# A change to a kernel

A Trainium2 kernel in raw Bass. Each change is traced through the code before it is run; then its result is given, and at the end why.

## The inputs

From the reference program:

~~~python
kernel_name = 'mk_early_fusion_d1_tok_img1024_r4_d589b7'
~~~

The reference program's inputs, by name, type and shape:

~~~text
x: float32 [32, 96, 96, 3]
txt: float32 [32, 128, 256]
L0_tok_W: float32 [256, 768]
L0_tok_b: float32 [256]
L0_attn_W_Q: float32 [256, 256]
L0_attn_W_K: float32 [256, 256]
L0_attn_W_V: float32 [256, 256]
L0_ffn_g_info: float32 [12, 2, 256]
L0_ffn_W_qkv: float32 [256, 768]
L0_ffn_W_proj: float32 [256, 256]
L0_ffn_b_proj: float32 [256]
~~~

## The kernel

This version passes the check below. Parts that the changes do not touch are left out, as marked.

~~~python
from contextlib import ExitStack
import concourse.bass as bass
from concourse import mybir
F32 = mybir.dt.float32
F16 = mybir.dt.float16
ALU = mybir.AluOpType
ACT = mybir.ActivationFunctionType
AX_X = mybir.AxisListType.X
B, D = 32, 256
NTOK, NTXT = 36, 128
T = NTOK + NTXT
PATCH = 768
H, DH, REG = 16, 16, 5
P = 128
TAIL = T - P
GAP = 64
PT = GAP + TAIL
NPAIR = B // 2
TQ = T + REG
QTAIL = TQ - P
KC = D // P
NE = B * NTOK // P
KE = PATCH // P
# ... lines 24 to 30 left out
C_ID, C_M0, C_MT, C_BB, C_OB = 0, 128, 256, 420, 548
C_REGBIG, C_NREG, C_REG, C_HALF = 612, 653, 694, 735
C_END = 737
def need(eng, sem, count):
    if not isinstance(count, int) or count > 0:
        eng.wait_ge(sem, count)
def upto(count, most):
    return min(count, most) if isinstance(count, int) else count
# ... lines 39 to 44 stand in the diff
                    emit(n, n % unroll, n // unroll)
            else:
                emit(t * unroll + (u - lag), (u - lag) % unroll, t + (u - lag) // unroll)
    for step in range(first, loop_from):
        one(step, None, 0)
    with eng.Fori(loop_from // unroll, loop_to // unroll) as t:
        for u in range(unroll):
            one(None, t, u)
    for step in range(loop_to, last):
        one(step, None, 0)
def fusion_program(nc, xt, txt, w_tok, b_tok, a_wqt, a_wkt, a_wv, f_wqkv, f_wqt, f_g, f_wp, f_bp, consts, consts16, out):
    scratch = {
        "h_tok": nc.dram_tensor("h_tok", (B * NTOK, D), F32).ap(),
        "q": nc.dram_tensor("q_split", (H, 2, DH, B, TQ), F16).ap(),
        "k": nc.dram_tensor("k_split", (H, 2, DH, B, T), F16).ap(),
        "sim": nc.dram_tensor("sim_parts", (2, H, B * T), F32).ap(),
        "cls": nc.dram_tensor("class_rows", (4, B * T), F16).ap(),
    }
    with ExitStack() as whole:
        def sb(name, shape, dt=F32, ctx=whole):
            return ctx.enter_context(nc.sbuf_tensor(name, shape, dt))
        con = sb("con", [P, C_END])
        ident16 = sb("ident16", [P, P], F16)
        h0 = sb("h0", [P, B, D])
        ht = sb("ht", [P, NPAIR, D])
        x2t = sb("x2t", [P, KC, B * T])
        wv2 = sb("wv2", [P, KC, D])
        wp = sb("wp", [P, KC, D])
        bp = sb("bp", [P, D])
        ident = con[:, C_ID:C_ID + P]
# ... lines 75 to 77 left out
def first_phase(nc, keep, scratch, xt, txt, w_tok, b_tok, a_wqt, a_wkt, a_wv, f_wqkv, f_wqt, f_g, f_wp, f_bp, consts):
    con, ident16, ident, h0, ht, x2t, wv2, wp, bp = keep
    with ExitStack() as ctx:
        def sb(name, shape, dt=F32):
            return ctx.enter_context(nc.sbuf_tensor(name, shape, dt))
        def sem(name):
            return ctx.enter_context(nc.semaphore(name))
        wt = sb("wt", [P, KE, D])
        bt = sb("bt", [P, D])
        wqt, wkt, wv = (sb(n, [P, KC, D]) for n in ("wqt", "wkt", "wv"))
        wqk = sb("wqk", [P, KC, D])
        wqk2 = sb("wqk2", [P, KC, 2 * D])
        wqt2 = sb("wqt2", [P, KC, D])
        gcol = sb("gcol", [P, KC])
        gsq = sb("gsq", [P, KC])
        gss = sb("gss", [P, KC])
        grn = sb("grn", [P, KC])
        gn = sb("gn", [P, KC])
        gblk = sb("gblk", [P, KC, H])
        wg = sb("wg", [P, KC, 32])
        mhalf = sb("mhalf", [P, 3])
        xi = [sb(f"xi{j}", [P, KE, P]) for j in range(3)]
        he = [sb(f"he{j}", [P, D]) for j in range(3)]
        st1, st2 = sb("st1", [P, 3, 6]), sb("st2", [P, 3, 6])
        mv1, mv2 = sb("mv1", [P, 3, 2]), sb("mv2", [P, 3, 2])
        ve1, ve2 = sb("ve1", [P, 3]), sb("ve2", [P, 3])
        rs1, rs2 = sb("rs1", [P, 3]), sb("rs2", [P, 3])
# ... lines 105 to 120 left out
            return ctx.enter_context(nc.psum_tensor(name, shape, F32))
        pT = ps("pT", [P, 2, 512])
        pP = ps("pP", [P, 2, 512])
# ... lines 124 to 130 stand in the diff
                 "wg_done wg_ready id16_ready st1_done mv1_done ve1_done rs1_done x1_ready t1_done x1t_ready qt_done qt_ready "
                 "v_done v_ready s_done sm_done nm_ready p_ready sum_added rsum_ready pt_done pts_ready pv_done h1_done "
                 "st2_done mv2_done ve2_done rs2_done x2_ready t2_done x2t_ready q_done q_hi q_lo q_dup k_done k_hi k_lo "
                 "sim_done sim_evac dve_turn pool_turn sp_turn").split()
        s = {n: sem(n) for n in names}
        st_he = [sem(f"st_he{j}") for j in range(3)]
# ... lines 137 to 172 stand in the diff
                        sp.dma_start(h0[NTOK:P, bass.ds(n * 2 + b, 1), :],
                                     txt[bass.ds(n * 2 + b, 1), 0:P - NTOK, :].rearrange("b t d -> t b d")).then_inc(ld_h[k], 16)
                        sp.dma_start(ht[GAP * b:GAP * b + TAIL, bass.ds(n, 1), :],
                                     txt[bass.ds(n * 2 + b, 1), P - NTOK:NTXT, :].rearrange("b t d -> t b d")).then_inc(ld_h[k], 16)
                def store_q(n, k, half):
                    sp.wait_ge(s["q_dup"], 2 * n + 2)
                    for i, src in enumerate((qh, ql)):
                        for c in range(KC):
                            dst = scratch["q"][c * 8:c * 8 + 8, i, :, :, :].rearrange("h d b t -> h d (b t)")
                            sp.dma_start(dst[:, :, bass.ds(n * 2 * TQ, 2 * TQ)],
                                         src[k][:, c, :, :].rearrange("p b t -> p (b t)")).then_inc(st_q[k], 16)
                def store_k(n, k, half):
                    sp.wait_ge(s["k_lo"], n + 1)
                    for i, src in enumerate((kh, kl)):
                        for c in range(KC):
                            dst = scratch["k"][c * 8:c * 8 + 8, i, :, :, :].rearrange("h d b t -> h d (b t)")
                            sp.dma_start(dst[:, :, bass.ds(n * 2 * T, 2 * T)], src[k][:, c, :]).then_inc(st_k[k], 16)
                def store_sim(n, k, half):
                    sp.wait_ge(s["sim_evac"], n + 1)
                    sp.sem_inc(s["sp_turn"], 1)
# ... lines 193 to 199 stand in the diff
                    sp.wait_ge(st_k[j], 64 * NPAIR // 2)
                    sp.wait_ge(st_s[j], 32 * NPAIR // 2)
            @block.gpsimd
            def _(pool):
                for i, (t, value) in enumerate(((ht[32:64, :, :], 0.0), (p2[:, P:P + PT], 0.0), (mx[96:P, :], 0.0),
                                                (mv1[96:P, :, :], 0.0), (mv2[96:P, :, :], 0.0), (su[:, :], 1.0),
# ... lines 206 to 214 stand in the diff
                        pool.sem_inc(s["pool_turn"], 1)
                        pool.tensor_scalar(ve[:, :], mv[:, :, 1], EPS, 1.0, ALU.add, ALU.mult).then_inc(s[f"ve{i}_done"], 1)
                        pool.wait_ge(s[f"ve{i}_done"], n + 1)
                        pool.tensor_tensor(rs[:, :], ve[:, :], mhalf[:, :], ALU.pow).then_inc(s[f"rs{i}_done"], 1)
                        pool.wait_ge(s[f"rs{i}_done"], n + 1)
                    return emit
                def register_copies(n, k, half):
                    pool.wait_ge(s["q_lo"], n + 1)
                    pool.sem_inc(s["pool_turn"], 1)
                    for i, t in enumerate((qh[k], ql[k])):
                        t3 = t[:, :, :, :].rearrange("p c b t -> p (c b) t")
# ... lines 226 to 260 stand in the diff
                            w = PT if j == 2 else P
                            mm = pe.transpose(pT[:, c, j * P:j * P + w], x[0:w, j, c * P:(c + 1) * P], ident[0:w, 0:w])
                    mm.then_inc(s[done], 1)
                def t1(n, k, half):
                    pe.wait_ge(s["x1_ready"], 3 * n + 3)
                    need(pe, s["x2t_ready"], (n - 2) * 2)
                    transpose_in(x1, "t1_done")
                def t2(n, k, half):
                    pe.wait_ge(s["x2_ready"], 3 * n + 3)
                    need(pe, s["x1t_ready"], upto((n + 3) * 2, 2 * NPAIR))
# ... lines 271 to 276 stand in the diff
                                           x1t[k][:, c, :, :].rearrange("p b t -> p (b t)"), start=(c == 0), stop=(c == KC - 1))
                    mm.then_inc(s["qt_done"], 1)
                def rows_by(lhs, rhs, done):
                    for b in range(2):
                        for c in range(KC):
                            pe.matmul(pV[:, 0, b * D:(b + 1) * D], lhs(b, c, 0, P), rhs(c), start=(c == 0), stop=(c == KC - 1))
                    for b in range(2):
                        w = GAP if b == 0 else TAIL
                        for c in range(KC):
                            mm = pe.matmul(pV[GAP * b:GAP * b + w, 1, 0:D], lhs(b, c, P, w), rhs(c), start=(c == 0), stop=(c == KC - 1))
# ... lines 287 to 292 stand in the diff
                def scores(n, k, half):
                    pe.wait_ge(s["qt_ready"], n + 1)
                    need(pe, s["sm_done"], 3 * n)
                    flat = x1t[k][:, :, :, :].rearrange("p c b t -> p c (b t)")
                    for b in range(2):
                        for c in range(KC):
                            pe.matmul(pS[:, b * P:(b + 1) * P], qt[:, c, b * T:b * T + P], flat[:, c, b * T:b * T + P],
                                      start=(c == 0), stop=(c == KC - 1))
                    for b in range(2):
                        w = GAP if b == 0 else TAIL
                        for c in range(KC):
                            mm = pe.matmul(pS[GAP * b:GAP * b + w, 2 * P:2 * P + T], qt[:, c, b * T + P:b * T + P + w],
                                           flat[:, c, b * T:b * T + T], start=(c == 0), stop=(c == KC - 1))
                    mm.then_inc(s["s_done"], 1)
# ... lines 307 to 312 stand in the diff
                    pe.transpose(pR[0:PT, 2 * P + PT:2 * P + 2 * PT], p2[0:PT, P:P + PT], ident[0:PT, 0:PT]).then_inc(s["pt_done"], 1)
                def context(n, k, half):
                    pe.wait_ge(s["pts_ready"], (n + 1) * 2)
                    need(pe, s["v_ready"], upto((n + 2) * 2, 2 * NPAIR))
                    for b in range(2):
                        pe.matmul(pV[:, 0, b * D:(b + 1) * D], pts[:, b * P:(b + 1) * P], v0[k][:, b, :], start=True, stop=True)
                    for b in range(2):
                        w = GAP if b == 0 else TAIL
                        pe.matmul(pV[GAP * b:GAP * b + w, 1, 0:D], pts[:, 2 * P + GAP * b:2 * P + GAP * b + w], v0[k][:, b, :],
                                  start=True, stop=False, skip_group_check=True)
                    pe.matmul(pV[0:PT, 1, 0:D], ptt[0:PT, :], vt[k][0:PT, :], start=False, stop=True,
                              skip_group_check=True).then_inc(s["pv_done"], 1)
                def qk_columns(n, col, done):
                    for m in range(KC):
                        for c in range(KC):
                            mm = pe.matmul(pP[:, m, 0:2 * T], wqk2[:, c, col + m * P:col + (m + 1) * P],
                                           x2t[:, c, bass.ds(n * 2 * T, 2 * T)], start=(c == 0), stop=(c == KC - 1))
# ... lines 330 to 335 stand in the diff
                    pe.wait_ge(s["q_lo"], n + 1)
                    qk_columns(n, D, "k_done")
                def simparts(n, k, half):
                    pe.wait_ge(s["q_hi"], 2 * n + 2)
                    need(pe, s["pts_ready"], upto((n + 2) * 2, 2 * NPAIR))
                    for c in range(KC):
                        pe.matmul(pR[32:64, 0:2 * T], con[:, C_OB + 32 * c:C_OB + 32 * c + 32], qsq[:, c, :],
                                  start=(c == 0), stop=(c == KC - 1), skip_group_check=True)
# ... lines 344 to 356 stand in the diff
                    for b in range(2):
                        nc.scalar.activation(p0[:, b, :], sm[:, b * P:(b + 1) * P], ACT.Exp, bias=nm[:, b:b + 1],
                                             accum_out=su[:, b:b + 1]).then_inc(s["p_ready"], 1)
# ... lines 360 to 365 left out
                def qt_copy(n, k, half):
                    act.wait_ge(s["qt_done"], n + 1)
                    need(act, s["s_done"], n)
                    nc.scalar.activation(qt[:, :, :], pP[:, :, 0:2 * T], ACT.Copy).then_inc(s["qt_ready"], 1)
                def v_copy(n, k, half):
                    act.wait_ge(s["v_done"], n + 1)
                    nc.scalar.activation(v0[k][:, :, :].rearrange("p b d -> p (b d)"), pV[:, 0, :], ACT.Copy).then_inc(s["v_ready"], 1)
                    nc.scalar.activation(vt[k][0:PT, :], pV[0:PT, 1, 0:D], ACT.Copy).then_inc(s["v_ready"], 1)
                def x1t_copy(n, k, half):
                    act.wait_ge(s["t1_done"], n + 1)
                    need(act, s["s_done"], n - 1)
                    nc.scalar.activation(x1t[k][:, :, :, 0:P], pT[:, :, 0:2 * P].rearrange("p c (b t) -> p c b t", b=2),
                                         ACT.Copy).then_inc(s["x1t_ready"], 1)
                    nc.scalar.activation(x1t[k][:, :, :, P:T],
                                         pT[:, :, 2 * P:3 * P].rearrange("p c (b t) -> p c b t", b=2)[:, :, :, 0:TAIL],
                                         ACT.Copy).then_inc(s["x1t_ready"], 1)
                def q_high(n, k, half):
                    act.wait_ge(s["q_done"], n + 1)
                    need(act, st_q[k], half * 64)
                    need(act, s["sim_done"], n)
                    q4 = pP[:, :, 0:2 * T].rearrange("p c (b t) -> p c b t", b=2)
                    nc.scalar.activation(qsq[:, :, :], pP[:, :, 0:2 * T], ACT.Square).then_inc(s["q_hi"], 1)
                    nc.scalar.activation(qh[k][:, :, :, 0:T], q4, ACT.Copy, scale=0.25).then_inc(s["q_hi"], 1)
                def k_high(n, k, half):
                    act.wait_ge(s["k_done"], n + 1)
                    need(act, st_k[k], half * 64)
                    nc.scalar.activation(kh[k][:, :, :], pP[:, :, 0:2 * T], ACT.Copy).then_inc(s["k_hi"], 1)
                def sim_copy(n, k, half):
# ... lines 394 to 423 stand in the diff
                def width(j):
                    return PT if j == 2 else P
# ... lines 426 to 433 left out
                def normalise(n, x, mv, rs, ready):
                    for j in range(3):
                        w = width(j)
                        dve.tensor_scalar(x[0:w, j, :], rows(n, j), mv[0:w, j, 0:1], rs[0:w, j:j + 1],
                                          ALU.subtract, ALU.mult).then_inc(s[ready], 1)
                def stats1(n, k, half):
                    dve.wait_ge(ld_h[k], half * 96 + 96)
                    stats(n, st1, mv1, 1)
                def norm1(n, k, half):
                    dve.wait_ge(s["rs1_done"], n + 1)
                    need(dve, s["t1_done"], n)
                    normalise(n, x1, mv1, rs1, "x1_ready")
                def masks(n, k, half):
                    dve.wait_ge(s["s_done"], n + 1)
                    need(dve, s["p_ready"], 5 * n)
# ... lines 449 to 454 left out
                    dve.tensor_scalar(nm[:, :], mx[:, :], -1.0, None, ALU.mult).then_inc(s["nm_ready"], 1)
                def sums(n, k, half):
# ... lines 457 to 460 left out
                def pts_copy(n, k, half):
                    dve.wait_ge(s["pt_done"], n + 1)
                    need(dve, s["pv_done"], n)
                    dve.tensor_copy(pts[:, :], pR[:, 0:2 * P + PT]).then_inc(s["pts_ready"], 1)
                    dve.tensor_copy(ptt[0:PT, :], pR[0:PT, 2 * P + PT:2 * P + 2 * PT]).then_inc(s["pts_ready"], 1)
                def h1_stats2(n, k, half):
                    dve.wait_ge(s["pv_done"], n + 1)
                    dve.wait_ge(s["rsum_ready"], n + 1)
                    for j in range(3):
                        r = width(j)
                        src = pV[:, 0, j * D:(j + 1) * D] if j < 2 else pV[0:PT, 1, 0:D]
                        dve.scalar_tensor_tensor(out=rows(n, j), in0=src, scalar=rsum[0:r, j:j + 1], in1=rows(n, j),
                                                 op0=ALU.mult, op1=ALU.add).then_inc(s["h1_done"], 1)
                    dve.wait_ge(s["h1_done"], 3 * n + 3)
                    stats(n, st2, mv2, 2)
                def norm2(n, k, half):
                    dve.wait_ge(s["rs2_done"], n + 1)
                    need(dve, s["t2_done"], n)
                    normalise(n, x2, mv2, rs2, "x2_ready")
                def x2t_copy(n, k, half):
# ... lines 481 to 485 left out
                def q_low(n, k, half):
                    dve.wait_ge(s["q_hi"], 2 * n + 2)
                    q4 = pP[:, :, 0:2 * T].rearrange("p c (b t) -> p c b t", b=2)
                    dve.scalar_tensor_tensor(out=ql[k][:, :, :, 0:T], in0=q4, scalar=0.25, in1=qh[k][:, :, :, 0:T],
                                             op0=ALU.mult, op1=ALU.subtract).then_inc(s["q_lo"], 1)
# ... lines 491 to 497 stand in the diff
    con, ident16, ident, h0, ht, x2t, wv2, wp, bp = keep
    with ExitStack() as ctx:
        def sb(name, shape, dt=F32):
            return ctx.enter_context(nc.sbuf_tensor(name, shape, dt))
        def sem(name):
            return ctx.enter_context(nc.semaphore(name))
        def ps(name, shape):
            return ctx.enter_context(nc.psum_tensor(name, shape, F32))
        QW = H * TQ + 32
        qs = [sb(f"qs{j}", [P, QW], F16) for j in range(4)]
        ks = [sb(f"ks{j}", [P, H, KPAD], F16) for j in range(4)]
# ... lines 509 to 512 left out
        em = sb("em", [P, H, TQ])
        et = sb("et", [P, H // 2, TQ])
        xc = [sb(f"xc{j}", [P, KC, 2 * T]) for j in range(2)]
        vm = [sb(f"vm{j}", [P, H, 32]) for j in range(4)]
        vt = [sb(f"vt2_{j}", [P, H, 32]) for j in range(4)]
        os_ = sb("os", [P, 4, TQ])
        rd = sb("rd", [P, 2, H])
# ... lines 520 to 541 left out
        s = {n: sem(n) for n in names}
        ld_set = sem("ld_set")
        ld_sim, nrm_ready, class_step, ext_t, ext_b, st_class = (sem(m) for m in (
            "ld_sim", "nrm_ready", "class_step", "ext_transposed", "range_spread", "st_class"))
        ld_stack = [sem(f"ld_stack{j}") for j in range(4)]
        ld_shift = [sem(f"ld_shift{j}") for j in range(4)]
        ld_xc = [sem(f"ld_xc{j}") for j in range(2)]
        st_out = [sem(f"st_out{j}") for j in range(2)]
# ... lines 550 to 555 left out
        DVE_SETUP = 2 * 5
        LOOP = (8, 32)
        NSTEP = 36
        def tiles(group):
# ... lines 560 to 569 left out
        with nc.Block() as block:
            @block.gpsimd
            def _(pool):
# ... lines 573 to 579 left out
                for i, (t, value) in enumerate(blank):
                    pool.memset(t, value).then_inc(s["set_up"], 1)
                    pool.wait_ge(s["set_up"], i + 1)
# ... lines 583 to 594 left out
            def _(sp):
                for i, dst in enumerate((sq, num)):
                    sp.dma_start(dst.rearrange("p (h t) -> p h t", h=H),
                                 scratch["sim"][i, :, :].rearrange("h (p t) -> p h t", t=QUARTER)).then_inc(ld_sim, 16)
                def load_features(n, k):
                    q3 = qs[k][:, 0:H * TQ].rearrange("p (h t) -> p h t", h=H)
                    for r in range(2):
                        sp.dma_start(q3[32 * r:32 * r + 32, :, :],
                                     scratch["q"][:, :, :, bass.ds(n, 1), :].rearrange("h k d b t -> (k d) h (b t)")).then_inc(ld_stack[k], 16)
                    sp.dma_start(ks[k][0:32, :, 0:T],
                                 scratch["k"][:, :, :, bass.ds(n, 1), :].rearrange("h k d b t -> (k d) h (b t)")).then_inc(ld_stack[k], 16)
                    for r, i in ((32, 1), (48, 0)):
                        sp.dma_start(ks[k][r:r + 16, :, 0:T],
                                     scratch["k"][:, i, :, bass.ds(n, 1), :].rearrange("h d b t -> d h (b t)")).then_inc(ld_stack[k], 16)
                def load_classes(n, k):
                    q3 = qs[k][:, 0:H * TQ].rearrange("p (h t) -> p h t", h=H)
                    for i, dst in enumerate((q3[64:66, :, 0:T], ks[k][64:66, :, 0:T])):
                        row = scratch["cls"][2 * i:2 * i + 2, bass.ds(n * T, T)].rearrange("r (a t) -> r a t", a=1)
                        sp.dma_start(dst, row.broadcast_to([2, H, T])).then_inc(ld_stack[k], 16)
                def load_stack(n, k, half):
                    need(sp, s["b_done"], NG * (n - 3))
                    load_features(n, k)
                    load_classes(n, k)
                def load_xc(n, k, half):
# ... lines 619 to 621 left out
                    need(sp, s["v_done"], 3 * (p - 1))
                    sp.dma_start(xc[k // 2][:, :, :], x2t[:, :, bass.ds(p * 2 * T, 2 * T)]).then_inc(ld_xc[k // 2], 16)
                def load_shift(n, k, half):
                    sp.wait_ge(s["mt_evac"], 2 * n + 2)
                    q3 = qs[k][:, 0:H * TQ].rearrange("p (h t) -> p h t", h=H)
                    q4 = qs[k][:, 0:H * TQ].rearrange("p (g e t) -> p g e t", e=2, t=TQ)
# ... lines 628 to 638 left out
                        sp.dma_start(out[bass.ds(p * 2 + b, 1), P:T, :].rearrange("b t d -> t (b d)"),
                                     ot[pp][GAP * b:GAP * b + TAIL, 2, :]).then_inc(st_out[pp], 16)
                for n in range(3):
# ... lines 642 to 656 stand in the diff
                for j in range(2):
                    sp.wait_ge(st_out[j], 48 * NPAIR // 2)
            @block.tensor
            def _(pe):
                pe.wait_ge(class_step, 8)
                pe.transpose(p_ext[0:2, 0:P], ext[:, :], ident).then_inc(ext_t, 1)
# ... lines 663 to 665 left out
                pe.wait_ge(s["set_up"], SETUP)
                pe.wait_ge(s["dve_set_up"], DVE_SETUP)
                def logits(pD, group, n, k, rows, shifted):
                    for h, at, slot in tiles(group):
# ... lines 670 to 677 left out
                        mm = pe.matmul(pD[at:at + m, slot * w:(slot + 1) * w], lhs, rhs, start=True, stop=True)
                    return mm
# ... lines 680 to 693 left out
                def pv_group(a):
                    def emit(n, k, half):
# ... lines 696 to 704 left out
                        for q in range(4):
                            h = 4 * a + q
                            dst = pO[32 * q:32 * q + 32, a // 2, (a % 2) * TQ:(a % 2 + 1) * TQ]
                            mm = pe.matmul(dst, vt[k][:, h, :], et[:, h // 2, :], start=False, stop=True, skip_group_check=True)
                        mm.then_inc(s["pv_done"], 1)
                    return emit
                def max_rows(n, k, half):
# ... lines 712 to 717 left out
                    pe.transpose(pM16[0:8, P:2 * P], mh[k % 2][:, 16:24], ident16[:, :]).then_inc(s["mt_done"], 1)
                def c1_first(n, k, half):
# ... lines 720 to 722 left out
                    else:
                        pe.wait_ge(s["v_ready"], upto(6 * (pair_of(n, half, k) + 2), 6 * NPAIR))
                    need(pe, s["of_copied"], n)
                    for a in range(4):
                        mm = pe.transpose(pX[:, 0, a * P:(a + 1) * P], os_[:, a, 0:P], ident)
                    mm.then_inc(s["c1_done"], 1)
                def c1_tail(n, k, half):
                    pe.wait_ge(s["mt_evac"], upto(2 * n + 6, 2 * B))
                    pe.sem_inc(s["pe_turn"], 1)
                    for a in range(4):
                        mm = pe.transpose(pX[0:QTAIL, 1, a * P:(a + 1) * P], os_[:, a, P:TQ], ident)
                    mm.then_inc(s["c1_done"], 1)
                def c2(n, k, half):
                    pe.wait_ge(s["on_ready"], 2 * n + 2)
                    for c in range(KC):
                        pe.transpose(pX[:, 0, c * TQ:c * TQ + P], on[:, 0, c * P:(c + 1) * P], ident)
                        mm = pe.transpose(pX[:, 0, c * TQ + P:(c + 1) * TQ], on[0:QTAIL, 1, c * P:(c + 1) * P], ident[0:QTAIL, 0:QTAIL])
                    mm.then_inc(s["c2_done"], 1)
                def rows_of(part, lhs, w_, done):
                    for b in range(2) if part == 0 else (part - 1,):
                        w, t, at = (GAP if b == 0 else TAIL, P, GAP * b) if part == 0 else (P, 0, 0)
                        dst = pX[at:at + w, 1, 0:D] if part == 0 else pX[:, 0, b * D:(b + 1) * D]
                        for c in range(KC):
                            mm = pe.matmul(dst, lhs(b, c, t, w), w_[:, c, :], start=(c == 0), stop=(c == KC - 1))
                    mm.then_inc(s[done], 1)
                def vproj(part):
# ... lines 749 to 774 left out
            def _(act):
                act.wait_ge(ld_sim, 32)
                nc.scalar.activation(nrm, sq, ACT.Sqrt).then_inc(nrm_ready, 1)
                act.wait_ge(s["set_up"], SETUP)
                act.wait_ge(class_step, CLASS_STEPS)
                def mt_copy(n, k, half):
# ... lines 781 to 783 left out
                    nc.scalar.activation(mr[k % 2][:, :], pM16[0:16, 0:P], ACT.Copy).then_inc(s["mt_evac"], 1)
                    nc.scalar.activation(mrt[k % 2][:, :], pM16[0:8, P:2 * P], ACT.Copy).then_inc(s["mt_evac"], 1)
                def os_copy(i):
                    def emit(n, k, half):
                        act.wait_ge(s["pv_done"], 4 * n + 2 * i + 2)
                        need(act, s["c1_done"], 2 * n)
                        nc.scalar.activation(os_[:, 2 * i:2 * i + 2, :].rearrange("p a t -> p (a t)"), pO[:, i, 0:2 * TQ],
                                             ACT.Copy).then_inc(s["os_ready"], 1)
                    return emit
                def of_copy(n, k, half):
                    act.wait_ge(s["c2_done"], n + 1)
                    nc.scalar.activation(of[k % 2][:, 0:KC * TQ], pX[:, 0, 0:KC * TQ], ACT.Copy).then_inc(s["of_copied"], 1)
                def v_tails(n, k, half):
# ... lines 797 to 799 left out
                    need(act, s["pv_done"], 4 * (n - 2))
                    for b in range(2):
                        src = pX[GAP * b:GAP * b + TAIL, 1, 0:D].rearrange("p (g e d) -> p g e d", e=2, d=DH)
                        dst = vt[k + b][:, :, 0:16].rearrange("p (g e) d -> p g e d", e=2)
                        for e in range(2):
                            nc.scalar.activation(dst[GAP * e:GAP * e + TAIL, :, e, :], src[:, :, e, :], ACT.Copy).then_inc(s["v_ready"], 1)
                def v_first(n, k, half):
# ... lines 807 to 809 left out
                    for b in range(2):
                        nc.scalar.activation(vm[k + b][:, :, 0:16], pX[:, 0, b * D:(b + 1) * D].rearrange("p (h d) -> p h d", h=H),
                                             ACT.Copy).then_inc(s["v_ready"], 1)
                def e_group(i):
                    tail, g = GROUPS[i]
                    def emit(n, k, half):
                        act.wait_ge(s["b_done"], NG * n + i + 1)
                        need(act, s["pv_done"], 4 * (n - 1) + i // 3 + 1)
                        dst = (et if tail else em)[:, 2 * g:2 * g + 2, :].rearrange("p a t -> p (a t)")
                        nc.scalar.activation(dst, pB[i % 2][:, 0:2 * TQ], ACT.Exp).then_inc(s["e_ready"], 1)
                    return emit
                between = {0: [(3, B, os_copy(1))], 1: [(1, B, mt_copy)], 7: [(3, B, of_copy), (2, B, os_copy(0))], 9: [(1, B, v_tails)],
                           11: [(1, B, v_first)]}
# ... lines 823 to 831 stand in the diff
                    chain[0] += 1
                    dve.wait_ge(class_step, chain[0])
                step(dve.memset(ones2[:, :], 1.0))
                dve.wait_ge(nrm_ready, 1)
                step(dve.reciprocal(rec, nrm))
                step(dve.scalar_tensor_tensor(out=cos, in0=num, scalar=1.0 / H, in1=rec, op0=ALU.mult, op1=ALU.mult))
                step(dve.tensor_reduce(sim[:, :], cos.rearrange("p (h t) -> p t h", h=H), AX_X, ALU.add))
                step(dve.tensor_scalar(nsim[:, :], sim[:, :], -1.0, None, ALU.mult))
                big = con[:, C_REGBIG:C_REGBIG + QUARTER]
                step(dve.tensor_tensor_reduce(junk[:, 0, :], nsim[:, :], big, 1.0, -3e38, ALU.subtract, ALU.max, ext[:, 0:1]))
                step(dve.tensor_tensor_reduce(junk[:, 1, :], sim[:, :], big, 1.0, -3e38, ALU.subtract, ALU.max, ext[:, 1:2]))
                step(dve.memset(cls[:, :, :], 0.0))
                dve.wait_ge(ext_t, 1)
                step(dve.tensor_reduce(g2[:, :], p_ext[0:2, 0:P], AX_X, ALU.max))
                step(dve.tensor_scalar(gd[:, :], ident[0:2, 0:2], g2[:, 0:1], None, ALU.mult))
                dve.wait_ge(ext_b, 1)
                step(dve.tensor_copy(rng[:, :], p_rng[:, 0:2]))
                step(dve.tensor_tensor(dd[:, 0:1], rng[:, 0:1], rng[:, 1:2], ALU.add))
                step(dve.tensor_scalar(dd[:, 1:2], dd[:, 0:1], 0.9, None, ALU.mult))
                step(dve.tensor_scalar(pos[:, :], sim[:, :], rng[:, 0:1], dd[:, 1:2], ALU.add, ALU.is_gt))
                nreg = con[:, C_NREG:C_NREG + QUARTER]
                reg = con[:, C_REG:C_REG + QUARTER]
                step(dve.tensor_tensor(ca[:, :], pos[:, :], nreg, ALU.mult))
                step(dve.scalar_tensor_tensor(out=cn[:, :], in0=ca[:, :], scalar=-1.0, in1=nreg, op0=ALU.mult, op1=ALU.add))
                step(dve.tensor_scalar(cls[:, 3, :], ca[:, :], -CLASS, None, ALU.mult))
                step(dve.tensor_tensor(ca[:, :], ca[:, :], reg, ALU.add))
# ... lines 858 to 863 stand in the diff
                        dve.wait_ge(s["a_done"], NG * n + i + 1)
                        c0 = 16 + 2 * g if tail else 2 * g
                        dve.tensor_reduce(mx[k % 2][:, c0:c0 + 2], pA[i % 2][:, 0:2 * T].rearrange("p (a t) -> p a t", t=T),
                                          AX_X, ALU.max).then_inc(s["a_max"], 1)
                    return emit
                def negate(n, k, half):
                    dve.wait_ge(s["a_max"], NG * n + NG)
                    need(dve, s["mt_done"], n - 1)
                    dve.tensor_scalar(mh[k % 2][:, :], mx[k % 2][:, :], -1.0, -CLASS, ALU.mult, ALU.max).then_inc(s["mh_ready"], 1)
# ... lines 873 to 879 left out
                def norm(i):
                    def emit(n, k, half):
                        r = QTAIL if i else P
                        dve.wait_ge(s["rd_ready"], 2 * n + 1 + i)
                        need(dve, s["c2_done"], n)
                        t4 = pX[0:r, i, :].rearrange("p (h e) -> p h e", e=32)
                        dve.scalar_tensor_tensor(out=on[0:r, i, :].rearrange("p (h d) -> p h d", h=H), in0=t4[:, :, 0:16],
                                                 scalar=con[0:r, C_HALF + i:C_HALF + i + 1],
                                                 in1=rd[0:r, i, :].rearrange("p (h a) -> p h a", a=1).broadcast_to([r, H, DH]),
                                                 op0=ALU.mult, op1=ALU.mult).then_inc(s["on_ready"], 1)
# ... lines 890 to 964 left out
~~~

## The check

Each version is built for the chip and then run in the instruction-level simulator with its race detector on. The run must end, and the outputs must be finite and agree with the reference within bounds. A version can fail by a data race, a semaphore race, a deadlock, NaN or inf, wrong values, a read of memory that it has not written, or a refusal by the build. The simulator fills memory that was never written with NaN and refuses most reads of bytes that still belong to an earlier tile.

## Change 1, to the kernel above

~~~diff
--- before.py
+++ after.py
@@ -39,6 +39,8 @@
 def run_steps(eng, stages, first, loop_from, loop_to, last, unroll):
     def one(step, t, u):
         for lag, total, emit in stages:
+            if t is not None and lag + total <= loop_from:
+                continue
             if t is None:
                 n = step - lag
                 if 0 <= n < total:
@@ -124,7 +126,7 @@
         pV = ps("pV", [P, 2, 512])
         pS = ps("pS", [P, 512])
         pR = ps("pR", [P, 512])
-        ld_w0, ld_w1, ld_w2 = sem("ld_w0"), sem("ld_w1"), sem("ld_w2")
+        ld_wt, ld_w0, ld_w1, ld_w2, ld_w3 = (sem(m) for m in ("ld_wt", "ld_w0", "ld_w1", "ld_w2", "ld_w3"))
         ld_xi = [sem(f"ld_xi{j}") for j in range(3)]
         ld_h = [sem(f"ld_h{j}") for j in range(2)]
         names = ("cleared e_done e_evac wqk_done wqk_ready gsq_ready gss_done gss_ready grn_ready gn_ready gblk_ready "
@@ -137,36 +139,44 @@
         st_q = [sem(f"st_q{j}") for j in range(2)]
         st_k = [sem(f"st_k{j}") for j in range(2)]
         st_s = [sem(f"st_s{j}") for j in range(2)]
+        EARLY = 3
         NS = 20
         LOOP = (6, 16)
         with nc.Block() as block:
             @block.sync
             def _(sp):
-                sp.dma_start(wt[:, :, :], w_tok).then_inc(ld_w0, 16)
+                def load_patches(n):
+                    sp.dma_start(xi[n % 3][:, :, :], xt[:, n, :, :]).then_inc(ld_xi[n % 3], 16)
+                sp.dma_start(wt[:, 0:KE // 2, :], w_tok[:, 0:KE // 2, :]).then_inc(ld_wt, 16)
+                load_patches(0)
+                sp.dma_start(wt[:, KE // 2:KE, :], w_tok[:, KE // 2:KE, :]).then_inc(ld_w0, 16)
+                load_patches(1)
                 sp.dma_start(bt[:, :], b_tok.broadcast_to([P, D])).then_inc(ld_w0, 16)
                 sp.dma_start(con[:, :], consts).then_inc(ld_w0, 16)
-                for j in range(3):
-                    sp.dma_start(xi[j][:, :, :], xt[:, j, :, :]).then_inc(ld_xi[j], 16)
+                load_patches(2)
                 for dst, src in ((wqt, a_wqt), (wkt, a_wkt), (wv, a_wv)):
                     sp.dma_start(dst[:, :, :], src).then_inc(ld_w1, 16)
-                sp.dma_start(wqk2[:, :, :], f_wqkv[:, :, 0:2 * D]).then_inc(ld_w2, 16)
-                sp.dma_start(wv2[:, :, :], f_wqkv[:, :, 2 * D:3 * D]).then_inc(ld_w2, 16)
+                sp.dma_start(gcol[:, :], f_g).then_inc(ld_w2, 16)
                 sp.dma_start(wqt2[:, :, :], f_wqt).then_inc(ld_w2, 16)
-                sp.dma_start(gcol[:, :], f_g).then_inc(ld_w2, 16)
-                sp.dma_start(wp[:, :, :], f_wp).then_inc(ld_w2, 16)
-                sp.dma_start(bp[:, :], f_bp.broadcast_to([P, D])).then_inc(ld_w2, 16)
-                for g in range(NE // 3):
-                    for j in range(3):
-                        n = 3 * g + j
-                        sp.wait_ge(s["e_evac"], n + 1)
-                        sp.dma_start(scratch["h_tok"][n * P:(n + 1) * P, :], he[j][:, :]).then_inc(st_he[j], 16)
-                        if n + 3 < NE:
-                            sp.dma_start(xi[j][:, :, :], xt[:, n + 3, :, :]).then_inc(ld_xi[j], 16)
-                for j in range(3):
-                    sp.wait_ge(st_he[j], 16 * NE // 3)
-                sp.wait_ge(s["cleared"], 1)
+                def embedded(n, k, half):
+                    sp.wait_ge(s["e_evac"], n + 1)
+                    sp.dma_start(scratch["h_tok"][n * P:(n + 1) * P, :], he[n % 3][:, :]).then_inc(st_he[n % 3], 16)
+                    if n + 3 < NE:
+                        load_patches(n + 3)
+                def late_weights(n, k, half):
+                    sp.dma_start(wqk2[:, :, :], f_wqkv[:, :, 0:2 * D]).then_inc(ld_w3, 16)
+                    sp.dma_start(wv2[:, :, :], f_wqkv[:, :, 2 * D:3 * D]).then_inc(ld_w3, 16)
+                    sp.dma_start(wp[:, :, :], f_wp).then_inc(ld_w3, 16)
+                    sp.dma_start(bp[:, :], f_bp.broadcast_to([P, D])).then_inc(ld_w3, 16)
+                for n in range(EARLY):
+                    embedded(n, 0, 0)
                 def load_h(n, k, half):
                     need(sp, s["st1_done"], (n - 1) * 3)
+                    if isinstance(n, int) and n == 0:
+                        sp.wait_ge(s["cleared"], 1)
+                    tiles = -(-(n + 1) * 2 * NTOK // P) if isinstance(n, int) and n < 7 else NE
+                    for j in range(3):
+                        need(sp, st_he[j], 16 * ((tiles + 2 - j) // 3))
                     for b in range(2):
                         tok = scratch["h_tok"][bass.ds(n * 2 * NTOK + b * NTOK, NTOK), :]
                         sp.dma_start(h0[0:NTOK, bass.ds(n * 2 + b, 1), :], tok).then_inc(ld_h[k], 16)
@@ -193,7 +203,8 @@
                     for i in range(2):
                         sp.dma_start(scratch["sim"][i, :, bass.ds(n * 2 * T, 2 * T)],
                                      ss[k][32 * (1 - i):32 * (1 - i) + H, :]).then_inc(st_s[k], 16)
-                run_steps(sp, [(-1, NPAIR, load_h), (4, NPAIR, store_q), (4, NPAIR, store_k), (4, NPAIR, store_sim)],
+                run_steps(sp, [(-1, NPAIR, load_h), (-EARLY, NE, lambda n, k, half: embedded(n, k, half) if n >= EARLY else None),
+                               (0, 1, late_weights), (4, NPAIR, store_q), (4, NPAIR, store_k), (4, NPAIR, store_sim)],
                           -1, 6, 14, NS, 2)
                 for j in range(2):
                     sp.wait_ge(st_q[j], 64 * NPAIR // 2)
@@ -206,9 +217,10 @@
                                                 (mhalf[:, :], -0.5), (wg[:, :, :], 0.0))):
                     pool.memset(t, value).then_inc(s["cleared"], 1)
                     pool.wait_ge(s["cleared"], i + 1)
-                pool.wait_ge(s["gss_ready"], 1)
-                pool.tensor_tensor(grn[:, :], gss[:, :], mhalf[:, 0:KC], ALU.pow).then_inc(s["grn_ready"], 1)
-                pool.wait_ge(s["grn_ready"], 1)
+                def weights(n, k, half):
+                    pool.wait_ge(s["gss_ready"], 1)
+                    pool.tensor_tensor(grn[:, :], gss[:, :], mhalf[:, 0:KC], ALU.pow).then_inc(s["grn_ready"], 1)
+                    pool.wait_ge(s["grn_ready"], 1)
                 def rstd(mv, ve, rs, i):
                     def emit(n, k, half):
                         pool.wait_ge(s[f"mv{i}_done"], (n + 1) * 3)
@@ -226,35 +238,40 @@
                         pool.tensor_copy(t3[:, :, T:TQ], t3[:, :, 0:REG]).then_inc(s["q_dup"], 1)
                         pool.wait_ge(s["q_dup"], 2 * n + i + 1)
                         pool.sem_inc(s["pool_turn"], 1)
-                run_steps(pool, [(4, NPAIR, register_copies), (0, NPAIR, rstd(mv1, ve1, rs1, 1)), (3, NPAIR, rstd(mv2, ve2, rs2, 2))],
+                run_steps(pool, [(1, 1, weights), (4, NPAIR, register_copies), (0, NPAIR, rstd(mv1, ve1, rs1, 1)), (3, NPAIR, rstd(mv2, ve2, rs2, 2))],
                           0, 6, 16, NS, 2)
             @block.tensor
             def _(pe):
-                pe.wait_ge(ld_w0, 48)
-                for n in range(NE):
+                def embed(n, k, half):
+                    step = n - EARLY
                     pe.wait_ge(ld_xi[n % 3], 16 * (n // 3 + 1))
-                    if n >= 2:
-                        pe.wait_ge(s["e_evac"], n - 1)
+                    need(pe, s["e_evac"], n - 1)
+                    if step >= 0:
+                        need(pe, s["qt_ready"], step - 2)
+                        need(pe, s["k_lo"], step - 4)
                     for c in range(KE):
+                        if n == 0 and c in (0, KE // 2):
+                            pe.wait_ge(ld_w0 if c else ld_wt, 48 if c else 16)
                         mm = pe.matmul(pP[:, n % 2, 0:D], xi[n % 3][:, c, :], wt[:, c, :], start=(c == 0), stop=(c == KE - 1))
                     mm.then_inc(s["e_done"], 1)
-                pe.wait_ge(ld_w1, 48)
-                for i in range(KC):
-                    for c in range(KC):
-                        mm = pe.matmul(pV[:, 0, i * D:(i + 1) * D], wqt[:, c, i * P:(i + 1) * P], wkt[:, c, :],
-                                       start=(c == 0), stop=(c == KC - 1))
-                mm.then_inc(s["wqk_done"], 1)
-                pe.wait_ge(s["gsq_ready"], 1)
-                pe.matmul(pR[:, 0:KC], con[:, C_BB:C_BB + P], gsq[:, :], start=True, stop=True).then_inc(s["gss_done"], 1)
-                pe.wait_ge(s["gblk_ready"], KC)
-                for i in range(KC):
-                    for c in range(KC):
-                        mm = pe.matmul(pS[:, i * H:(i + 1) * H], wqt2[:, c, i * P:(i + 1) * P], gblk[:, c, :],
-                                       start=(c == 0), stop=(c == KC - 1))
-                mm.then_inc(s["wg_done"], 1)
-                pe.wait_ge(s["wqk_ready"], 1)
-                pe.wait_ge(s["wg_ready"], 1)
-                pe.wait_ge(s["e_evac"], NE)
+                def weights(n, k, half):
+                    pe.wait_ge(ld_w1, 48)
+                    for i in range(KC):
+                        for c in range(KC):
+                            mm = pe.matmul(pV[:, 0, i * D:(i + 1) * D], wqt[:, c, i * P:(i + 1) * P], wkt[:, c, :],
+                                           start=(c == 0), stop=(c == KC - 1))
+                    mm.then_inc(s["wqk_done"], 1)
+                    pe.wait_ge(s["gsq_ready"], 1)
+                    pe.matmul(pR[:, 0:KC], con[:, C_BB:C_BB + P], gsq[:, :], start=True, stop=True).then_inc(s["gss_done"], 1)
+                def weights_g(n, k, half):
+                    pe.wait_ge(s["gblk_ready"], KC)
+                    for i in range(KC):
+                        for c in range(KC):
+                            mm = pe.matmul(pR[:, i * H:(i + 1) * H], wqt2[:, c, i * P:(i + 1) * P], gblk[:, c, :],
+                                           start=(c == 0), stop=(c == KC - 1))
+                    mm.then_inc(s["wg_done"], 1)
+                for n in range(EARLY):
+                    embed(n, 0, 0)
                 def transpose_in(x, done):
                     for c in range(KC):
                         for j in range(3):
@@ -271,6 +288,8 @@
                     transpose_in(x2, "t2_done")
                 def qproj(n, k, half):
                     need(pe, s["k_lo"], n - 2)
+                    if isinstance(n, int) and n + 2 + EARLY < NE:
+                        pe.wait_ge(s["e_evac"], n + 3 + EARLY)
                     for m in range(KC):
                         for c in range(KC):
                             mm = pe.matmul(pP[:, m, 0:2 * T], wqk[:, c, m * P:(m + 1) * P],
@@ -287,6 +306,8 @@
                     mm.then_inc(s[done], 1)
                 def vproj(n, k, half):
                     pe.wait_ge(s["x1t_ready"], (n + 1) * 2)
+                    if isinstance(n, int) and n == 0:
+                        pe.wait_ge(s["wqk_ready"], 1)
                     need(pe, s["h1_done"], (n - 1) * 3)
                     flat = x1t[k][:, :, :, :].rearrange("p c b t -> p c (b t)")
                     rows_by(lambda b, c, t, w: flat[:, c, b * T + t:b * T + t + w], lambda c: wv[:, c, :], "v_done")
@@ -307,6 +328,8 @@
                 def ptrans(n, k, half):
                     pe.wait_ge(s["p_ready"], 5 * n + 5)
                     need(pe, s["sim_evac"], n - 1)
+                    if isinstance(n, int) and n == 0:
+                        pe.wait_ge(s["wg_ready"], 1)
                     for b in range(2):
                         pe.transpose(pR[:, b * P:(b + 1) * P], p0[:, b, :], ident)
                     pe.transpose(pR[:, 2 * P:2 * P + PT], p2[0:PT, 0:P], ident[0:PT, 0:PT])
@@ -330,6 +353,8 @@
                     mm.then_inc(s[done], 1)
                 def qcols(n, k, half):
                     pe.wait_ge(s["x2t_ready"], (n + 1) * 2)
+                    if isinstance(n, int) and n == 0:
+                        pe.wait_ge(ld_w3, 64)
                     need(pe, s["qt_ready"], upto(n + 3, NPAIR))
                     qk_columns(n, 0, "q_done")
                 def kcols(n, k, half):
@@ -344,13 +369,15 @@
                         mm = pe.matmul(pR[0:32, 0:2 * T], wg[:, c, :], x2t[:, c, bass.ds(n * 2 * T, 2 * T)],
                                        start=(c == 0), stop=(c == KC - 1), skip_group_check=True)
                     mm.then_inc(s["sim_done"], 1)
-                run_steps(pe, [(2, NPAIR, vproj), (4, NPAIR, t2), (2, NPAIR, qproj), (1, NPAIR, t1), (3, NPAIR, ptrans),
+                run_steps(pe, [(-EARLY, NE, lambda n, k, half: embed(n, k, half) if n >= EARLY else None), (1, 1, weights), (2, 1, weights_g),
+                               (2, NPAIR, vproj), (4, NPAIR, t2), (2, NPAIR, qproj), (1, NPAIR, t1), (3, NPAIR, ptrans),
                                (4, NPAIR, qcols), (2, NPAIR, scores), (3, NPAIR, context), (4, NPAIR, kcols),
                                (4, NPAIR, simparts)], 0, *LOOP, NS, 2)
             @block.scalar
             def _(act):
-                act.wait_ge(s["wqk_done"], 1)
-                nc.scalar.activation(wqk[:, :, :].rearrange("p c d -> p (c d)"), pV[:, 0, :], ACT.Copy, scale=1.0 / 16.0).then_inc(s["wqk_ready"], 1)
+                def wqk_copy(n, k, half):
+                    act.wait_ge(s["wqk_done"], 1)
+                    nc.scalar.activation(wqk[:, :, :].rearrange("p c d -> p (c d)"), pV[:, 0, :], ACT.Copy, scale=1.0 / 16.0).then_inc(s["wqk_ready"], 1)
                 def exps(n, k, half):
                     act.wait_ge(s["nm_ready"], n + 1)
                     need(act, s["pt_done"], n)
@@ -394,30 +421,34 @@
                     act.wait_ge(s["sim_done"], n + 1)
                     need(act, st_s[k], half * 32)
                     nc.scalar.activation(ss[k][:, :], pR[0:64, 0:2 * T], ACT.Copy).then_inc(s["sim_evac"], 1)
-                run_steps(act, [(3, NPAIR, exps), (2, NPAIR, v_copy), (2, NPAIR, qt_copy), (1, NPAIR, x1t_copy), (4, NPAIR, q_high),
+                run_steps(act, [(1, 1, wqk_copy), (3, NPAIR, exps), (2, NPAIR, v_copy), (2, NPAIR, qt_copy), (1, NPAIR, x1t_copy), (4, NPAIR, q_high),
                                 (4, NPAIR, k_high), (4, NPAIR, sim_copy)], 0, *LOOP, NS, 2)
             @block.vector
             def _(dve):
                 dve.wait_ge(ld_w0, 48)
-                dve.tensor_copy(ident16[:, :], ident).then_inc(s["id16_ready"], 1)
-                for n in range(NE):
+                def embed_bias(n, k, half):
                     dve.wait_ge(s["e_done"], n + 1)
-                    if n >= 3:
-                        dve.wait_ge(st_he[n % 3], 16 * (n // 3))
+                    need(dve, st_he[n % 3], 16 * (n // 3))
                     dve.tensor_tensor(he[n % 3][:, :], pP[:, n % 2, 0:D], bt[:, :], ALU.add).then_inc(s["e_evac"], 1)
-                dve.wait_ge(ld_w2, 96)
-                dve.tensor_tensor(gsq[:, :], gcol[:, :], gcol[:, :], ALU.mult).then_inc(s["gsq_ready"], 1)
-                dve.wait_ge(s["gss_done"], 1)
-                dve.tensor_copy(gss[:, :], pR[:, 0:KC]).then_inc(s["gss_ready"], 1)
-                dve.wait_ge(s["grn_ready"], 1)
-                dve.tensor_tensor(gn[:, :], gcol[:, :], grn[:, :], ALU.mult).then_inc(s["gn_ready"], 1)
-                dve.wait_ge(s["gn_ready"], 1)
-                for c in range(KC):
-                    dve.tensor_scalar(gblk[:, c, :], con[:, C_OB + 32 * c:C_OB + 32 * c + H], gn[:, c:c + 1], None,
-                                      ALU.mult).then_inc(s["gblk_ready"], 1)
-                dve.wait_ge(s["wg_done"], 1)
+                def weights(n, k, half):
+                    dve.tensor_copy(ident16[:, :], ident).then_inc(s["id16_ready"], 1)
+                    dve.wait_ge(ld_w2, 32)
+                    dve.tensor_tensor(gsq[:, :], gcol[:, :], gcol[:, :], ALU.mult).then_inc(s["gsq_ready"], 1)
+                    dve.wait_ge(s["gss_done"], 1)
+                    dve.tensor_copy(gss[:, :], pR[:, 0:KC]).then_inc(s["gss_ready"], 1)
+                def weights_g(n, k, half):
+                    dve.wait_ge(s["grn_ready"], 1)
+                    dve.tensor_tensor(gn[:, :], gcol[:, :], grn[:, :], ALU.mult).then_inc(s["gn_ready"], 1)
+                    dve.wait_ge(s["gn_ready"], 1)
+                    for c in range(KC):
+                        dve.tensor_scalar(gblk[:, c, :], con[:, C_OB + 32 * c:C_OB + 32 * c + H], gn[:, c:c + 1], None,
+                                          ALU.mult).then_inc(s["gblk_ready"], 1)
+                    dve.wait_ge(s["wg_done"], 1)
+                    dve.wait_ge(s["cleared"], 8)
+                    dve.tensor_copy(wg[:, :, 0:H], pR[:, 0:KC * H].rearrange("p (c h) -> p c h", c=KC)).then_inc(s["wg_ready"], 1)
+                for n in range(EARLY):
+                    embed_bias(n, 0, 0)
                 dve.wait_ge(s["cleared"], 8)
-                dve.tensor_copy(wg[:, :, 0:H], pS[:, 0:KC * H].rearrange("p (c h) -> p c h", c=KC)).then_inc(s["wg_ready"], 1)
                 def rows(n, j):
                     return h0[:, bass.ds(n * 2 + j, 1), :].rearrange("p a d -> p (a d)") if j < 2 else \
                         ht[0:PT, bass.ds(n, 1), :].rearrange("p a d -> p (a d)")
@@ -491,7 +522,8 @@
                 def k_low(n, k, half):
                     dve.wait_ge(s["k_hi"], n + 1)
                     dve.tensor_tensor(kl[k][:, :, :], pP[:, :, 0:2 * T], kh[k][:, :, :], ALU.subtract).then_inc(s["k_lo"], 1)
-                run_steps(dve, [(3, NPAIR, masks), (1, NPAIR, norm1), (4, NPAIR, x2t_copy), (3, NPAIR, sums), (3, NPAIR, pts_copy),
+                run_steps(dve, [(-EARLY, NE, lambda n, k, half: embed_bias(n, k, half) if n >= EARLY else None), (1, 1, weights), (2, 1, weights_g),
+                                (3, NPAIR, masks), (1, NPAIR, norm1), (4, NPAIR, x2t_copy), (3, NPAIR, sums), (3, NPAIR, pts_copy),
                                 (4, NPAIR, q_low), (0, NPAIR, stats1), (3, NPAIR, h1_stats2), (4, NPAIR, k_low), (3, NPAIR, norm2)],
                           0, 6, 16, NS, 2)
 def second_phase(nc, keep, scratch, consts16, out):
@@ -642,15 +674,20 @@
                     load_features(n, n)
                 load_xc(0, 0, 0)
                 sp.wait_ge(s["set_up"], SETUP)
-                sp.wait_ge(s["dve_set_up"], DVE_SETUP)
-                for j in range(4):
+                sp.wait_ge(s["dve_set_up"], DVE_SETUP // 2)
+                def second_registers(j):
                     q3 = qs[j][:, 0:H * TQ].rearrange("p (h t) -> p h t", h=H)
                     sp.dma_start(q3[65:66, :, T:TQ], consts16[0:1, 0:H * REG].rearrange("o (h t) -> o h t", h=H)).then_inc(ld_set, 16)
+                for j in (0, 1, 3):
+                    second_registers(j)
                 sp.wait_ge(class_step, CLASS_STEPS)
                 sp.dma_start(scratch["cls"].rearrange("r (p t) -> p r t", t=QUARTER), cls[:, :, :]).then_inc(st_class, 16)
                 sp.wait_ge(st_class, 16)
-                for n in range(3):
-                    load_classes(n, n)
+                load_classes(0, 0)
+                load_classes(1, 1)
+                sp.wait_ge(s["dve_set_up"], DVE_SETUP)
+                load_classes(2, 2)
+                second_registers(2)
                 start = lambda first, emit: lambda n, k, half: None if isinstance(n, int) and n < first else emit(n, k, half)
                 run_steps(sp, [(-1, B, start(3, load_stack)), (0, B, start(2, load_xc)), (1, B, load_shift), (3, B, store_out)],
                           0, 4, 28, NSTEP, 4)
@@ -823,9 +860,10 @@
                 run_steps(act, [stage for i in range(NG) for stage in [(2, B, e_group(i))] + between.get(i, [])], 0, *LOOP, NSTEP, 4)
             @block.vector
             def _(dve):
-                for j in (0, 2):
+                def set_up(j):
                     for t, value in blank_stack(j):
                         dve.memset(t, value).then_inc(s["dve_set_up"], 1)
+                set_up(0)
                 chain = [0]
                 def step(ins):
                     ins.then_inc(class_step, 1)
@@ -858,6 +896,7 @@
                 dve.tensor_scalar(cls[:, 0, :], ca[:, :], CLASS, None, ALU.mult)
                 dve.tensor_scalar(cls[:, 1, :], cn[:, :], CLASS, None, ALU.mult)
                 dve.tensor_scalar(cls[:, 2, :], cn[:, :], -CLASS, None, ALU.mult).then_inc(class_step, 1)
+                set_up(2)
                 def a_max(i):
                     tail, g = GROUPS[i]
                     def emit(n, k, half):
~~~

### Trace

1. The hunks in order.
- `run_steps`: inside the loop, a stage with `lag + total <= loop_from` is skipped.
- Semaphores: `ld_wt` and `ld_w3` are new; `EARLY = 3`.
- sync: `wt` loads in halves, patches interleave, weights split over `ld_w2` (2 DMAs) and `ld_w3` (4), embedding stores become a stage, `load_h` waits on `st_he`.
- gpsimd: the `grn` work becomes stage (1, 1).
- tensor: embedding in `pP` becomes a stage at lag -3; `weights`, `weights_g` become stages; `wg` product moves from `pS` to `pR`; waits added in `qproj`, `vproj`, `ptrans`, `qcols`.
- scalar: `wqk_copy` becomes a stage.
- vector: bias add, `weights`, `weights_g` become stages.
- Second phase: `set_up(2)` moves after the class chain; sync waits for `DVE_SETUP // 2` first.

2. Constants. NE = 32*36/128 = 9, KE = 6, KC = 2, NPAIR = 16. Embedding stage: lag -3, total 9, so n = step + 3 and the last n = 8 is at step 5. -3 + 9 = 6 <= loop_from 6: skipped in the loop for every engine using 6. Stages (1,1), (2,1), (0,1) also skip. The sync run starts at step -1, so n = 2 there, filtered by `n >= EARLY`; step 0 gives n = 3. NPAIR stages: lag + 16 >= 15, not skipped. Lambdas return None harmlessly. In the tail, n = 17 and up exceed total. For second-phase loops, loop_from 4 or 8 against B = 32 skips nothing.

3. Sync order. Prologue `embedded` 0..2 waits for `e_evac` 1..3 and loads patches 3..5 into `xi[n%3]`. Is `xi` free? `e_evac` n+1 follows `e_done` n+1, so the matmuls have read it. Step -1: `load_h(0)` with tiles = ceil(72/128) = 1, giving `st_he` waits 16*((3-j)//3) = 16, 0, 0; tile 0 holds rows 0..127, needed 0..71. n=1: ceil(144/128) = 2. n=3: ceil(288/128)=3, so 16 each. n=4: ceil(360/128) = 3. n=5: ceil(432/128) = 4, so j=0 is 32. n=6: ceil(504/128) = 4. n=7 and later: 9 tiles, 48 each.
At step t `load_h(t+1)` comes first, then `embedded(t+3)`. `load_h(6)` at step 5 wants 4 tiles, already issued; `load_h(7)` at step 6 is in the loop with symbolic n, so NE, after tile 8 at step 5. No self-deadlock.

4. `st_he` as a counted DMA semaphore: can a wait at 16 be met by pieces of two stores? Store n+3 on the same `he[j]` is issued after `e_evac` n+4, and `embed_bias(n+3)` waits `st_he >= 16*(n//3 + 1)` for the earlier store. So only one is in flight. The same holds for `ld_xi`: load n+3 follows the `embed(n)` read, which waited for load n. `load_h` waits 16, then 32, likewise ordered.

5. `ld_w0`: now three DMAs (second half of `wt`, `bt`, `con`), 48, full count. `ld_wt`: one DMA, 16. `ld_w2`: `gcol` and `wqt2`, 32. `ld_w3`: four, 64. The `embed(0)` waits: c = 0 on `ld_wt` 16, c = 3 on `ld_w0` 48. PE's first use of `con`/`ident` follows. Activation of the ident consumer in the second phase follows the block end. `wv2`, `wp`, `bp` are used in the second phase: PE waits for `ld_w3` 64 before `qcols(0)`, so they have landed.

6. `pP` sharing. Stages on PE at step t in order: embed(t+3), weights, weights_g, vproj(t-2), t2(t-4), qproj(t-2), t1(t-1), ptrans(t-3), qcols(t-4), scores, context, kcols(t-4), simparts. Embed n=3+t writes bank n%2, columns 0..255; waits `e_evac >= n-1`, meaning tile n-2 in that bank is evacuated. With step = t: `qt_ready >= t-2`, the count after qproj(t-3), run at step t-1: pair t-3 is the (t-2)th, so covered. `k_lo >= t-4`: kcols(t-5) at step t-1 is the (t-4)th. Covered.
qproj(n) at step n+2 writes both banks; must wait for evacuation of embed n+5, needing `e_evac >= n+6`; the wait is n+3+EARLY = n+6, for n+5 < 9, n <= 3 (step 5). n = 4 at step 6 is in the loop, n symbolic: embed 8 was at step 5, and qproj(3) there waited `e_evac >= 9`. At steps 0 and 1 there is no qproj; embed 3, 4 wait by `e_evac`. Bank of embed(5) at step 2 is 1. Good.
Is qcols(0) at step 4 ordered? It waits `qt_ready >= 3`, qproj(2) at step 4. Good.

7. Deadlock on vector: at step t the order is embed_bias(t+3), weights, weights_g, masks(t-3), norm1(t-1), x2t_copy, ... embed_bias needs `e_done` t+4 and `st_he` 16*(n//3): n = 3 needs store 0, issued in the sync prologue. n=6 at step 3 needs store 3, issued by sync at step 0 after `load_h(1)`, which wants `st1_done >= 0`. In general store n-3 = t is at sync step t-3, behind `load_h(t-2)` wanting `st1_done` 3(t-3), dve step t-3. Fine.
PE embed(t+3) needs `ld_xi` for patch t+3, issued by sync's embedded(t), sync step t-3. It needs `qt_ready` t-2, which is act's qt_copy(t-3) at step t-1, and `k_lo` t-4, dve k_low(t-5) at step t-1. Fine. Sync's `embedded(8)` at step 5 waits `e_evac` 9 from dve step 5, but `load_h(6)` waits `st1_done` 15, dve step 4. Dve stats1(6) at step 6 follows. Sync stage `store_q(t-4)` waits `q_dup` at the same step; the embedding comes earlier at that step. Fine.

8. Weights chain. PE weights (step 1): `wqk_done` on `pV` bank 0, then `gsq_ready` from dve weights at step 1, `gss_done` in `pR`. Act wqk_copy at step 1 reads `pV`; vproj(0) at step 2 waits `wqk_ready`, closing `pV` and `wqk` for qproj. Dve weights: `gss` copy from `pR`. Pool step 1 makes `grn`, before `rstd(1)` at step 1; dve weights_g at step 2 waits it, giving `gblk`; PE weights_g at step 2 waits `gblk_ready` 2, then overwrites `pR` columns 0..31. `gblk` is after `gss_ready`, so the read is complete. Dve waits `wg_done` at step 2. PE weights_g at step 2 precedes its other work, after embed(5); dve has embed_bias(5) earlier. Pool step 1 `weights` needs `gss_ready` at dve step 1, before dve norm1(0), which needs `rs1_done` 1 from pool step 0. No cycle.
PE t1(0) at step 1 follows PE weights, whose wait needs dve weights step 1, which is before norm1(0). Good. `gsq` reads `con` BB, loaded. `gss` read by dve then pool; `mhalf` is written by pool itself and waited.

9. `pR` next use: ptrans(0) at step 3 waits `wg_ready`. First-time `wg` read in simparts at step 4 follows. `pS` moved out; scores(0) no longer shares. The `wg` copy waits `cleared` 8, since pool zeroes `wg`. The memsets' printed entries are eight (ht, p2, mx, mv1, mv2, su, mhalf, wg), each waited by the pool. Act waits nothing on these; `su` is ordered through dve, which waits `cleared` 8.

10. `ht[32:64]` memset: `load_h(0)` waits `cleared` 1 before writing `ht` rows 0..35. Good; earlier order kept. `ident16` written by dve at step 1 now; who reads it in the first phase? No printed line does; the `id16_ready` reader, if any, is not printed. PE transposes here use `ident`, whose `ld_w0` wait is in `embed(0)`.
Act's first read of PE data is by semaphore. Sync stores need no constants.

11. `he` write by embed_bias(n), n = 0..2: `need` with 0 gives no wait. `bt` covered by dve's `ld_w0` 48. `h_tok` read after write: `st_he` full counts. The final old waits for all stores are met in `load_h(7)`.

12. Second phase. `dve_set_up` totals 10, 5 per stack, so DVE_SETUP // 2 = 5 is set 0 complete, if `blank_stack` yields 5 each. Increments come from one queue; set_up(2) comes after the class chain, so 5 cannot be met by set 2. Stacks 1 and 3 are pool's, `SETUP`. `second_registers` for 0, 1, 3 and classes 0, 1 run early; classes 2 and registers 2 after 10. But `load_features(n, n)` for n in range(3) precedes these waits, writing `qs[2]` rows 0..63; could the later memset of stack 2 overlap those rows? The old order already ran those loads before any set-up wait, so the move does not create that overlap; the `blank_stack` ranges are left out.

13. Class-chain order. PE waits `class_step` 8 before its transpose, and only afterwards `dve_set_up` 10; dve needs `ext_t` and `ext_b` in the chain, before set_up(2). Lines 663 to 665 stand between, before the set-up waits, so no cycle shows. Sync waits `CLASS_STEPS`, then 10, both dve's in order. Row 65 columns T..TQ in `second_registers(2)` and columns 0..T in `load_classes(2)` are disjoint. `ld_set` still totals 64.

14. Legality: the new `pR` product is fp32, 2*16 columns, one bank; dve reads PSUM; `ALU.pow` stays on gpsimd with SBUF operands. SBUF gains nothing.

15. Weighing. The riskiest new access is the embedding write into `pP` between projections; `qt_ready >= step - 2`, `k_lo >= step - 4` and qproj's `e_evac >= n + 6` close it. The reuse of `pR` closes on `wg_ready` in `ptrans(0)`. What remains is the unseen `blank_stack` and set-up consumers. The forecast is a pass.

Verdict before the run: it passes the check (chance of passing: 83 in 100).

### Result

The version passed the check.

## Why change 1 passed

A near version failed with a data race:

~~~text
RaceCondition: Single-core race (core 0)
WRITE(mv1) without proper synchronization with prior op WRITE(mv1) which is Pool instruction #8, but this WRITE is only synchronized with Pool instructions through #5.
Prior Instruction I-580 :  PL Memset wait:S[cleared]>=3 out=[dt.float32@mv1_set+576:[[6, 32], [1, 6]]] mode=Const constant=0  update:S[cleared]++1
Current Instruction I-1790 : DVE BNStatsAggregate out=[dt.float32@mv1_set:[[6, 128], [1, 2]]] in=[dt.float32@st1_set:[[18, 128], [1, 6]]]  update:S[mv1_done]++1
~~~

From that version to this one:

~~~diff
--- before.py
+++ after.py
@@ -449,4 +449,5 @@
                 for n in range(EARLY):
                     embed_bias(n, 0, 0)
+                dve.wait_ge(s["cleared"], 8)
                 def rows(n, j):
                     return h0[:, bass.ds(n * 2 + j, 1), :].rearrange("p a d -> p (a d)") if j < 2 else \
~~~

The easiest break was the first statistics write. Pool fills `mv1[96:P, :, :]` with 0.0 as its fourth memset, and the vector engine then runs `stats(n, st1, mv1, 1)` in `stats1(0)` at step 0.

The change moves the `wg` copy into `weights_g` at step 2 and gives it its own `dve.wait_ge(s["cleared"], 8)`, which is too late for step 0. The kept line is the `dve.wait_ge(s["cleared"], 8)` after the `embed_bias` prologue, ahead of `run_steps`. In the earlier kernel it stood at the same place, above the `wg` copy.

The near version differs by that one line, and its message names the pair: the Memset I-580, Pool #8, with `wait:S[cleared]>=3`, against I-1790, BNStatsAggregate over 128 partitions of `mv1`. Its "through #5" is likely the first memset: `stats1` waits `ld_h`, and `load_h(0)` waits `cleared` only to 1. If #8 is the fourth memset, #5 is the first.

The rule, that two writes need an order, comes from the check and the message. A late memset could zero statistics in partitions 96 to 127; not run.

On a chip. No chip run of this version is shown, and a pass in the simulator leaves that open.

The trace in hindsight. The forecast was right. No step decided it on the real risk: step 9 lists `mv1` among eight memsets and notes that dve waits `cleared` 8, but draws only `su` and `wg` from it and never sets the memset against `stats1(0)`. Step 15 ranks `pP` riskiest; its waits do hold.

Step 7 is false at "wanting `st1_done` 3(t-3), dve step t-3": that count covers pairs 0 to t-4, so it is met at dve step t-4, as its own 15 at step 4 shows. No cycle follows either way.

Step 8 is false at "`gsq` reads `con` BB" and "`gss` read by dve then pool": `gsq` is `gcol` squared, the `pR` matmul reads `con` BB and `gsq`, and dve writes `gss`, which pool then reads. The order it draws still holds.

Steps 10, 12 and 13 leaned on unprinted lines: `id16_ready` readers, `blank_stack`, the lines around the set-up waits. The pass settles these for the simulator only.

To carry over. When a one-time setup block moves to a later pipeline step, check each wait in it for other users: the wait, or an order through another engine, must still precede the first write by this engine to any bytes that another engine's memset fills.
